# A change to a kernel

A Trainium2 kernel in Tile. Each change is traced through the code before it is run; then its result is given, and at the end why.

## The inputs

The reference program's inputs, by name, type and shape:

~~~text
x: float32 [2, 512, 1024]
ctx_4096: float32 [2, 1024, 1024]
L0_attn_Wq: float32 [1024, 1024]
L0_attn_Wk: float32 [1024, 256]
L0_attn_Wv: float32 [1024, 256]
L0_attn_Wo: float32 [1024, 1024]
L0_xattn_x1_scale: float32 [1]
L0_xattn_x1_zp: float32 [1]
L0_xattn_x2_scale: float32 [1]
L0_xattn_x2_zp: float32 [1]
L0_ffn_weight: float32 [1024, 1024]
L0_ffn_bias: float32 [1024]
~~~

## The kernel

This version passes the check below.

~~~python
from contextlib import ExitStack
import math
import concourse.bass as bass
import concourse.tile as tile
from concourse import mybir
from concourse.masks import make_identity
from concourse._compat import with_exitstack
F32 = mybir.dt.float32
F16 = mybir.dt.float16
BF16 = mybir.dt.bfloat16
I32 = mybir.dt.int32
I16 = mybir.dt.int16
U8 = mybir.dt.uint8
AF = mybir.ActivationFunctionType
ALU = mybir.AluOpType
AX = mybir.AxisListType
PSUM = bass.MemoryType.PSUM
ET = mybir.EngineType
ORDERED = {ET.PE, ET.Activation, ET.DVE, ET.Pool}
B, T, D = 2, 512, 1024
T_ = T
NS = 12
AW, R0, RA, RH, RL = 8.0, 8.9, 11.6, 12.8, 13.9
TB, TC = 19.0, 35.0
SPL, TRN, ROW = 11.3, 12.2, 12.5
PVT = (9.3, 10.2, 11.4, 12.3)
ADD = ((1, 10.0), (2, 11.6), (3, 12.5))
SUM = 13.8
FIN = (14.2, 14.8, 16.0, 17.0, 18.0, 18.8, 20.0)
NT = T // 128
KT = D // 128
NH, NKV, HD = 32, 8, 32
GS = NH // NKV
EPS = 1e-5
NEG = -3.0e38
@with_exitstack
def layer_kernel(
    ctx: ExitStack,
    tc: tile.TileContext,
    x: bass.AP,
    cx: bass.AP,
    wq: bass.AP,
    wk: bass.AP,
    wv: bass.AP,
    wo: bass.AP,
    s1: bass.AP,
    z1: bass.AP,
    s2: bass.AP,
    z2: bass.AP,
    fwt: bass.AP,
    fb: bass.AP,
    cosd: bass.AP,
    sind: bass.AP,
    out: bass.AP,
):
    nc = tc.nc
    V, A, G, PE = nc.vector, nc.scalar, nc.gpsimd, nc.tensor
    A.preload_act_table_set("natural_log_exp_and_others")
    cnt = [0]
    def mk(pool, shape, dt, tag, **k):
        cnt[0] += 1
        return pool.tile(list(shape), dt, tag=tag, name=f"{tag}_{cnt[0]}", **k)
    const = ctx.enter_context(tc.tile_pool(name="const", bufs=1))
    small = ctx.enter_context(tc.tile_pool(name="small", bufs=4))
    big = ctx.enter_context(tc.tile_pool(name="big", bufs=1))
    ps_s = ctx.enter_context(tc.tile_pool(name="ps_s", bufs=2, space=PSUM))
    ps_t = ctx.enter_context(tc.tile_pool(name="ps_t", bufs=2, space=PSUM))
    ps_v = ctx.enter_context(tc.tile_pool(name="ps_v", bufs=3, space=PSUM))
    ps_a = ctx.enter_context(tc.tile_pool(name="ps_a", bufs=1, space=PSUM))
    rawp = ctx.enter_context(tc.tile_pool(name="rawp", bufs=4))
    qsp = ctx.enter_context(tc.tile_pool(name="qsp", bufs=4))
    t1 = ctx.enter_context(tc.tile_pool(name="t1", bufs=1))
    identf = mk(const, [128, 128], F32, "identf")
    make_identity(nc, identf)
    ident16 = mk(const, [128, 128], F16, "ident16")
    V.tensor_copy(ident16, identf)
    identb = mk(const, [128, 128], BF16, "identb")
    V.tensor_copy(identb, identf)
    ones = mk(const, [128, 128], F32, "ones")
    V.memset(ones, 1.0)
    onesb = mk(const, [128, 128], BF16, "onesb")
    V.memset(onesb, 1.0)
    nmask = mk(const, [128, 128], BF16, "nmask")
    V.memset(nmask, 0.0)
    G.affine_select(nmask, nmask, pattern=[[-1, 128]], compare_op=ALU.is_ge, fill=NEG, base=0, channel_multiplier=1)
    cosb = mk(const, [128, T], F32, "cosb")
    sinb = mk(const, [128, T], F32, "sinb")
    ctxT = [mk(big, [128, 2, KT, T], F16, f"ctx{b}") for b in range(B)]
    def rstd_of(mv, n=128):
        v = mk(small, [128, 1], F32, "rs_v")
        V.tensor_scalar(v, mv[:, 1:2], EPS, None, ALU.add)
        ln = mk(small, [128, 1], F32, "rs_ln")
        A.activation(ln, v, AF.Ln)
        y = mk(small, [128, 1], F32, "rs_y")
        A.activation(y, ln, AF.Exp, scale=-0.5)
        t = mk(small, [128, 1], F32, "rs_t")
        V.tensor_tensor(t, y, y, ALU.mult)
        V.scalar_tensor_tensor(t, t, -0.5, v, ALU.mult, ALU.mult)
        r = mk(small, [128, 1], F32, "rs_r")
        V.scalar_tensor_tensor(r, t, 1.5, y, ALU.add, ALU.mult)
        return r
    def stats(xt):
        st = mk(small, [128, 2, 6], F32, "bnst")
        for i in range(2):
            V.bn_stats(st[:, i, :], xt[:, i * 512:(i + 1) * 512])
        mv = mk(small, [128, 2], F32, "bnmv")
        V.bn_aggr(mv, st)
        return mv, rstd_of(mv)
    def wload(src):
        sv = src.rearrange("(k p) n -> p k n", p=128)
        raws = []
        for h in range(2):
            raw = mk(rawp, [128, 4, 256], F32, "raw")
            nc.sync.dma_start(out=raw, in_=sv[:, 4 * h:4 * h + 4, :])
            raws.append(raw)
        return raws
    def wsplit(raws, hi, lo):
        ss = mk(small, [128, 2], F32, "w_ss")
        for h in range(2):
            A.activation(hi[:, 4 * h:4 * h + 4, :], raws[h], AF.Square, accum_out=ss[:, h:h + 1])
        tot = mk(ps_s, [128, 512], F32, "s")
        PE.matmul(tot[:, 0:2], lhsT=ones, rhs=ss, start=True, stop=True)
        n2 = mk(small, [128, 1], F32, "w_n2")
        V.tensor_reduce(n2, tot[:, 0:2], AX.X, ALU.add)
        V.tensor_scalar(n2, n2, 1e-36, 1e38, ALU.max, ALU.min)
        ln = mk(small, [128, 1], F32, "w_ln")
        A.activation(ln, n2, AF.Ln)
        p = mk(small, [128, 1], F32, "w_p")
        A.activation(p, ln, AF.Exp, scale=-0.5)
        cnt[0] += 1
        p2 = const.tile([128, 1], F32, tag=f"w_p2_{cnt[0]}", name=f"w_p2_{cnt[0]}")
        V.tensor_scalar(p2.bitcast(I32), p.bitcast(I32), 0x7F800000, None, ALU.bitwise_and)
        sg = mk(small, [128, 1], F32, "w_sg")
        V.tensor_scalar(sg, p2, 16384.0, None, ALU.mult)
        for h in range(2):
            hs = slice(4 * h, 4 * h + 4)
            A.activation(hi[:, hs, :], raws[h], AF.Copy, scale=sg)
            V.scalar_tensor_tensor(lo[:, hs, :], raws[h], sg, hi[:, hs, :], ALU.mult, ALU.subtract)
        return p2
    def wsplit_at(T, src, wf, done):
        st = {}
        def load():
            st["raws"] = wload(src())
            st["w"] = wf()
        def squares():
            hi = st["w"][0]
            ss = st["ss"] = mk(small, [128, 2], F32, "w_ss")
            for h in range(2):
                A.activation(hi[:, 4 * h:4 * h + 4, :], st["raws"][h], AF.Square, accum_out=ss[:, h:h + 1])
        def total():
            st["tot"] = mk(ps_s, [128, 512], F32, "s")
            PE.matmul(st["tot"][:, 0:2], lhsT=ones, rhs=st["ss"], start=True, stop=True)
        def clamp():
            n2 = st["n2"] = mk(small, [128, 1], F32, "w_n2")
            V.tensor_reduce(n2, st["tot"][:, 0:2], AX.X, ALU.add)
            V.tensor_scalar(n2, n2, 1e-36, 1e38, ALU.max, ALU.min)
        def root():
            ln = mk(small, [128, 1], F32, "w_ln")
            A.activation(ln, st["n2"], AF.Ln)
            st["p"] = mk(small, [128, 1], F32, "w_p")
            A.activation(st["p"], ln, AF.Exp, scale=-0.5)
        def power():
            cnt[0] += 1
            p2 = st["p2"] = const.tile([128, 1], F32, tag=f"w_p2_{cnt[0]}", name=f"w_p2_{cnt[0]}")
            V.tensor_scalar(p2.bitcast(I32), st["p"].bitcast(I32), 0x7F800000, None, ALU.bitwise_and)
            st["sg"] = mk(small, [128, 1], F32, "w_sg")
            V.tensor_scalar(st["sg"], p2, 16384.0, None, ALU.mult)
            done(p2)
        def high(h):
            A.activation(st["w"][0][:, 4 * h:4 * h + 4, :], st["raws"][h], AF.Copy, scale=st["sg"])
        def low(h):
            hs = slice(4 * h, 4 * h + 4)
            V.scalar_tensor_tensor(st["w"][1][:, hs, :], st["raws"][h], st["sg"], st["w"][0][:, hs, :], ALU.mult, ALU.subtract)
        at_(T - 4, load)
        at_(T, squares)
        at_(T + 2.2, total)
        at_(T + 2.4, clamp)
        at_(T + 2.6, root)
        at_(T + 2.8, power)
        for h in range(2):
            at_(T + 3.3 + h, lambda h=h: high(h))
            at_(T + 4.6 + h, lambda h=h: low(h))
    def mm3(ps, wh, wl, ah, al, kt, nk, wside):
        pairs = ((wh, ah), (wl, ah), (wh, al)) if wside else ((ah, wh), (al, wh), (ah, wl))
        for i, (l, r) in enumerate(pairs):
            PE.matmul(ps, lhsT=l, rhs=r, start=(kt == 0 and i == 0), stop=(kt == nk - 1 and i == 2))
    def run(ps):
        for p in ps:
            p()
    ev = []
    def at_(t, fn):
        ev.append((t, len(ev), fn))
    def flush():
        for _, _, fn in sorted(ev, key=lambda v: v[:2]):
            fn()
        ev.clear()
    woT = []
    so = []
    def wo_prep(T, h):
        def half():
            if len(woT) == h:
                woT.append(mk(xnp, [128, 2, KT, 512], F16, "big16"))
            return woT[h]
        def done(n, p):
            s = const.tile([128, 1], F32, tag=f"so{n}", name=f"so{n}")
            V.tensor_tensor(s, p, wsc["v"], ALU.mult)
            V.reciprocal(s, s)
            V.tensor_scalar(s, s, 2.0 ** -24, None, ALU.mult)
            so.append(s)
        for c in range(2):
            n = 2 * h + c
            cs = slice(c * 256, (c + 1) * 256)
            wsplit_at(T + 5 * c, lambda n=n: wo[:, n * 256:(n + 1) * 256],
                      lambda cs=cs: (half()[:, 0, :, cs], half()[:, 1, :, cs]), lambda p, n=n: done(n, p))
    wsc = {}
    sc = mk(const, [128, 4], F32, "sc")
    for i, a in enumerate((s1, z1, s2, z2)):
        nc.sync.dma_start(out=sc[:, i:i + 1], in_=a.partition_broadcast(128))
    inv = mk(const, [128, 2], F32, "inv")
    cc = mk(const, [128, 2], F32, "cc")
    cu = mk(const, [128, 2], U8, "cu")
    rr = mk(const, [128, 2], F32, "rr")
    ncc = mk(const, [128, 2], F32, "ncc")
    s12 = mk(const, [128, 4], F32, "s12")
    for i in range(2):
        V.reciprocal(inv[:, i:i + 1], sc[:, 2 * i:2 * i + 1])
        V.tensor_copy(cu[:, i:i + 1], sc[:, 2 * i + 1:2 * i + 2])
        V.tensor_copy(cc[:, i:i + 1], cu[:, i:i + 1])
        V.tensor_tensor(rr[:, i:i + 1], sc[:, 2 * i + 1:2 * i + 2], cc[:, i:i + 1], ALU.subtract)
    V.tensor_scalar(ncc, cc, -1.0, None, ALU.mult)
    V.tensor_tensor(s12[:, 0:1], sc[:, 0:1], sc[:, 2:3], ALU.mult)
    V.scalar_tensor_tensor(s12[:, 1:2], rr[:, 0:1], -1.0, s12[:, 0:1], ALU.mult, ALU.mult)
    V.scalar_tensor_tensor(s12[:, 2:3], rr[:, 1:2], -1.0, s12[:, 0:1], ALU.mult, ALU.mult)
    V.tensor_tensor(s12[:, 3:4], rr[:, 0:1], rr[:, 1:2], ALU.mult)
    V.scalar_tensor_tensor(s12[:, 3:4], s12[:, 3:4], float(D), s12[:, 0:1], ALU.mult, ALU.mult)
    NTI = B * NT
    x2s = {}
    tl_st = [{} for _ in range(NTI)]
    def t_wo(i, T=None):
        b, tt = divmod(i, NT)
        st = tl_st[i]
        cols = slice(tt * 128, (tt + 1) * 128)
        def begin():
            st["xr"] = mk(rawp, [128, D], F32, "raw")
            nc.sync.dma_start(out=st["xr"], in_=x[b, cols, :])
            st["rt"] = mk(const, [128, 1], F32, f"rt{i}")
            st["x1"] = mk(qsp, [128, D], F32, "qst")
        def mm(h, k):
            if k == 0:
                st["ps"] = mk(ps_v, [128, 512], F32, "v")
            mm3(st["ps"], woT[h][:, 0, k, :], woT[h][:, 1, k, :], ctxT[b][:, 0, k, cols], ctxT[b][:, 1, k, cols], k, KT, False)
        def evac(h):
            for j in range(2):
                js = slice(h * 512 + j * 256, h * 512 + (j + 1) * 256)
                V.scalar_tensor_tensor(st["x1"][:, js], st["ps"][:, j * 256:(j + 1) * 256], so[2 * h + j], st["xr"][:, js], ALU.mult, ALU.add)
        def norm():
            mv, r = stats(st["x1"])
            a1 = mk(small, [128, 2], F32, "a1")
            V.tensor_tensor(a1[:, 0:1], r, inv[:, 0:1], ALU.mult)
            V.tensor_tensor(a1[:, 1:2], mv[:, 0:1], a1[:, 0:1], ALU.mult)
            V.tensor_tensor(a1[:, 1:2], sc[:, 1:2], a1[:, 1:2], ALU.subtract)
            q1u = mk(t1, [128, D], U8, "q8")
            V.tensor_scalar(q1u, st["x1"], a1[:, 0:1], a1[:, 1:2], ALU.mult, ALU.add)
            st["q1"] = mk(t1, [128, D], BF16, "q16")
            rs = mk(small, [128, 1], F32, "rsum")
            A.activation(st["q1"], q1u, AF.Identity, bias=ncc[:, 0:1], accum_out=rs)
            V.tensor_scalar(st["rt"], rs, s12[:, 2:3], s12[:, 3:4], ALU.mult, ALU.add)
        def turn():
            tp = mk(ps_s, [128, KT, 128], BF16, "s")
            for k in range(KT):
                PE.transpose(tp[:, k, :], st["q1"][:, k * 128:(k + 1) * 128], identb)
            st["q1T"] = mk(t1, [128, KT, 128], BF16, "q1T", bufs=3)
            A.activation(st["q1T"], tp, AF.Copy)
        if T is None:
            begin()
            for h in range(2):
                for k in range(KT):
                    mm(h, k)
                evac(h)
            norm()
            turn()
            return
        at_(T - 6, begin)
        for h in range(2):
            for k in range(KT):
                at_(T + 4 * h + 0.5 * k, lambda h=h, k=k: mm(h, k))
            at_(T + 4 * h + 4, lambda h=h: evac(h))
        at_(T + 8.5, norm)
        at_(T + 13, turn)
    xnp = ctx.enter_context(tc.tile_pool(name="xnp", bufs=2))
    with ExitStack() as at:
        kvp = at.enter_context(tc.tile_pool(name="kvp", bufs=1))
        wp = at.enter_context(tc.tile_pool(name="wp", bufs=2))
        rp = at.enter_context(tc.tile_pool(name="rp", bufs=2))
        pp = at.enter_context(tc.tile_pool(name="pp", bufs=2))
        kst = mk(kvp, [98, B, NKV, T], F16, "kst")
        G.memset(kst[96:98], 32768.0)
        vt = mk(kvp, [128, B, NT, NKV * HD], F32, "vt")
        xn = {}
        xts = []
        def xload():
            for j in range(B * NT):
                xt = mk(pp, [128, D], F32, "p1", bufs=2) if j % 4 < 2 else mk(qsp, [128, D], F32, "qst")
                b, tt = divmod(j, NT)
                nc.sync.dma_start(out=xt, in_=x[b, tt * 128:(tt + 1) * 128, :])
                xts.append(xt)
                yield
        def ln_tile(b, tt):
            if tt == 0:
                xn[b] = mk(xnp, [128, 2, KT, T], F16, "big16")
            xt = xts[b * NT + tt]
            mv, r = stats(xt)
            r10 = mk(small, [128, 1], F32, "r10")
            V.tensor_scalar(r10, r, 1024.0, None, ALU.mult)
            V.tensor_scalar(xt, xt, mv[:, 0:1], r10, ALU.subtract, ALU.mult)
            cols = slice(tt * 128, (tt + 1) * 128)
            for h in range(2):
                tp = mk(ps_s, [128, 4, 128], F32, "s")
                for j in range(4):
                    k = h * 4 + j
                    PE.transpose(tp[:, j, :], xt[:, k * 128:(k + 1) * 128], identf)
                ks = slice(h * 4, h * 4 + 4)
                A.activation(xn[b][:, 0, ks, cols], tp, AF.Copy)
                V.tensor_tensor(xn[b][:, 1, ks, cols], tp, xn[b][:, 0, ks, cols], ALU.subtract)
        def rope_mul(ps, st, i):
            if i == 0:
                st["u"] = mk(rp, [128, T_], F32, "ro_u")
                st["t"] = mk(rp, [128, T_], F32, "ro_s")
            u, t = st["u"], st["t"]
            if i == 0:
                V.tensor_tensor(t[0:64, :], ps[64:128, :], sinb[64:128, :], ALU.mult)
            elif i == 1:
                V.tensor_tensor(t[64:128, :], ps[0:64, :], sinb[0:64, :], ALU.mult)
            else:
                V.tensor_tensor(u, ps, cosb, ALU.mult)
        def rope_add(st):
            G.tensor_tensor(st["u"], st["u"], st["t"], ALU.add)
        def rope_hi(st):
            st["hl"] = mk(rp, [128, 2, T], F16, "ro_hl")
            A.copy(st["hl"][:, 0, :], st["u"])
        def rope_lo(st):
            V.tensor_tensor(st["hl"][:, 1, :], st["u"], st["hl"][:, 0, :], ALU.subtract)
        def wtile(pool=wp, tag="w_hl"):
            hl = mk(pool, [128, 2, KT, 256], F16, tag)
            return hl[:, 0], hl[:, 1]
        def vproj(b, tt, W):
            ps = mk(ps_v, [128, 512], F32, "v")
            for k in range(KT):
                cols = slice(tt * 128, (tt + 1) * 128)
                mm3(ps[:, 0:256], W[0][:, k, :], W[1][:, k, :], xn[b][:, 0, k, cols], xn[b][:, 1, k, cols], k, KT, False)
            A.activation(vt[:, b, tt, :], ps[:, 0:256], AF.Copy, scale=2.0 ** -14)
        def proj_at(T, dt, b, wf, c, pool, tag, fin, sp=1.0):
            st = {}
            cs = slice(c * 128, (c + 1) * 128)
            def piece(k, i):
                if k == 0 and i == 0:
                    st["ps"] = mk(pool, [128, 512], F32, tag)
                w = wf()
                l = w[0 if i != 1 else 1][:, k, cs]
                r = xn[b][:, 0 if i < 2 else 1, k, :]
                PE.matmul(st["ps"], lhsT=l, rhs=r, start=(k == 0 and i == 0), stop=(k == KT - 1 and i == 2))
            for k in range(KT):
                for i in range(3):
                    at_(T + dt * (k + i / 3), lambda k=k, i=i: piece(k, i))
            e = T + dt * KT - AW
            for i in range(3):
                at_(e + R0 + sp * i, lambda i=i: rope_mul(st["ps"], st, i))
            d = 2 * (sp - 1)
            at_(e + d + RA, lambda: rope_add(st))
            at_(e + d + RH, lambda: rope_hi(st))
            at_(e + d + RL, lambda: rope_lo(st))
            at_(e + d + RL + 0.1, lambda: fin(st["hl"]))
        def kproj_at(T, dt, b, c):
            def fin(hl):
                gs = slice(4 * c, 4 * c + 4)
                for j in range(3):
                    nc.sync.dma_start(out=kst[32 * j:32 * j + 32, b, gs, :], in_=hl[:, j // 2, :])
            proj_at(T, dt, b, lambda: Wk, c, ps_t, "t", fin)
        def stage_a(T, dt, u):
            g, b = units[u]
            def fin(hl):
                qst = un[u]["qst"] = mk(qsp, [98, GS, T_], F16, "qst")
                for j in range(3):
                    nc.sync.dma_start(out=qst[32 * j:32 * j + 32, :, :], in_=hl[:, j % 2, :])
            proj_at(T, dt, b, lambda: W[g // 2], g % 2, ps_a, "a", fin)
        def vproj_at(T, b, tt):
            st = {}
            def mm():
                st["ps"] = mk(ps_v, [128, 512], F32, "v")
                for k in range(KT):
                    cols = slice(tt * 128, (tt + 1) * 128)
                    mm3(st["ps"][:, 0:256], Wv[0][:, k, :], Wv[1][:, k, :], xn[b][:, 0, k, cols], xn[b][:, 1, k, cols], k, KT, False)
            at_(T, mm)
            at_(T + 2.2, lambda: A.activation(vt[:, b, tt, :], st["ps"][:, 0:256], AF.Copy, scale=2.0 ** -14))
        def stage_b(T, u, sp=1.0):
            g, b = units[u]
            st = un[u]
            st["nm"] = None
            def tile_(j, qt, n, per, h0):
                if j == 0:
                    st["nm"] = mk(small, [128, GS, NT], F32, "nm")
                ps = st["s", j] = mk(ps_s, [128, 512], F32, "s")
                pv = ps[:, 0:per * n].rearrange("p (h n) -> p h n", n=n)
                for h in range(per):
                    PE.matmul(pv[:, h, :], lhsT=st["qst"][0:96, h0 + h, qt * 128:(qt + 1) * 128], rhs=kst[0:96, b, g, 0:n], start=True, stop=False)
                    PE.matmul(pv[:, h, n - 128:n], lhsT=identb, rhs=nmask, start=False, stop=True)
            def reduce_(j, qt, n, per, h0):
                pv = st["s", j][:, 0:per * n].rearrange("p (h n) -> p h n", n=n)
                V.tensor_reduce(st["nm"][:, h0:h0 + per, qt], pv, AX.X, ALU.max, negate=True)
            def split():
                nm = st["nm"].rearrange("p a b -> p (a b)")
                r = st["r"] = mk(small, [128, 2, GS * NT], F16, "rhl")
                V.tensor_scalar(r[:, 0, :], nm, 2.0 ** -15, None, ALU.mult)
                V.scalar_tensor_tensor(r[:, 1, :], nm, 2.0 ** -15, r[:, 0, :], ALU.mult, ALU.subtract)
            def turn():
                st["tp"] = mk(ps_s, [128, 128], F16, "s")
                PE.transpose(st["tp"][0:32, :], st["r"].rearrange("p a b -> p (a b)"), ident16)
            def rows():
                rt = mk(small, [32, 128], F16, "rt")
                A.copy(rt, st["tp"][0:32, :])
                nc.sync.dma_start(out=st["qst"][96:98, :, :], in_=rt)
            j = 0
            for qt in (3, 2, 1, 0):
                n = 128 * (qt + 1)
                per = 512 // n if qt < 2 else 1
                for h0 in range(0, GS, per):
                    a = (j, qt, n, per, h0)
                    at_(T + sp * j, lambda a=a: tile_(*a))
                    at_(T + sp * j + 0.5, lambda a=a: reduce_(*a))
                    j += 1
            e = T + (sp - 1) * j
            at_(e + SPL, split)
            at_(e + TRN, turn)
            at_(e + ROW, rows)
        def stage_c(T, u):
            g, b = units[u]
            st = un[u]
            def tile_(j, kc, q0, n, per, h0):
                ps = st["t", j] = mk(ps_t, [128, 512], F32, "t")
                sv = ps[:, 0:per * n].rearrange("p (h n) -> p h n", n=n)
                for h in range(per):
                    PE.matmul(sv[:, h, :], lhsT=kst[0:98, b, g, q0:q0 + 128], rhs=st["qst"][0:98, h0 + h, q0:T_], start=True, stop=True)
            def exp_(j, kc, q0, n, per, h0):
                if h0 == 0:
                    st["p", kc] = mk(pp, [128, GS, n], F32, f"p{kc}", bufs=2 if kc < 2 else 1)
                sv = st["t", j][:, 0:per * n].rearrange("p (h n) -> p h n", n=n)
                A.activation(st["p", kc][:, h0:h0 + per, :], sv, AF.Exp, scale=W[g // 2, "c"])
            def select(kc):
                d = st["p", kc][:, :, 0:128]
                G.affine_select(d, d, pattern=[[0, GS], [1, 128]], compare_op=ALU.is_ge, fill=0.0, base=0, channel_multiplier=-1)
            def pv(kc):
                q0 = 128 * kc
                if kc == 0:
                    st["pv"] = mk(ps_v, [128, 512], F32, "v")
                for h in range(GS):
                    PE.matmul(st["pv"][32 * h:32 * h + 32, q0:T_], lhsT=vt[:, b, kc, 32 * g:32 * g + 32], rhs=st["p", kc][:, h, :],
                              start=(kc == 0), stop=(kc == NT - 1), tile_position=(0, 32 * h))
            def add(kc):
                q0 = 128 * kc
                G.tensor_tensor(st["p", 0][:, :, q0:T_], st["p", 0][:, :, q0:T_], st["p", kc], ALU.add)
            def sums():
                st["sp"] = mk(ps_v, [128, 512], F32, "v")
                for h in range(GS):
                    PE.matmul(st["sp"][32 * h:32 * h + 32, :], lhsT=ones[:, 0:32], rhs=st["p", 0][:, h, :], start=True, stop=True, tile_position=(0, 32 * h))
            def inv_a():
                st["cn"] = mk(rp, [128, 512], F32, "ro_n", bufs=1)
                A.activation(st["cn"], st["sp"], AF.Ln)
            def inv_b():
                st["y"] = mk(rp, [128, 512], F32, "ro_y", bufs=1)
                A.activation(st["y"], st["cn"], AF.Exp, scale=-1.0)
            def n1():
                V.tensor_tensor(st["cn"], st["sp"], st["y"], ALU.mult)
            def n2():
                V.scalar_tensor_tensor(st["y"], st["cn"], -2.0, st["y"], ALU.add, ALU.mult)
            def n3():
                V.scalar_tensor_tensor(st["cn"], st["pv"], -1.0, st["y"], ALU.mult, ALU.mult)
            def hi_():
                A.copy(ctxT[b][:, 0, g, :], st["cn"])
            def lo_():
                V.tensor_tensor(ctxT[b][:, 1, g, :], st["cn"], ctxT[b][:, 0, g, :], ALU.subtract)
            j = 0
            for kc in range(NT):
                q0 = 128 * kc
                n = T_ - q0
                per = 512 // n if kc > 1 else 1
                for h0 in range(0, GS, per):
                    a = (j, kc, q0, n, per, h0)
                    at_(T + j + 0.6, lambda a=a: tile_(*a))
                    at_(T + j + 0.9, lambda a=a: exp_(*a))
                    j += 1
            for kc, t in enumerate((4.3, 8.3, 10.3, 11.3)):
                at_(T + t, lambda kc=kc: select(kc))
            for kc, t in enumerate(PVT):
                at_(T + t, lambda kc=kc: pv(kc))
            for kc, t in ADD:
                at_(T + t, lambda kc=kc: add(kc))
            at_(T + SUM, sums)
            for d, fn in zip(FIN, (inv_a, inv_b, n1, n2, n3, hi_, lo_)):
                at_(T + d, fn)
        units = []
        for g in range(NKV):
            units.append((g, 0))
            if g:
                units.append((g - 1, 1))
        units.append((NKV - 1, 1))
        un = [{} for _ in units]
        NU = len(units)
        W = {}
        def qprep_at(T, gc):
            def done(pq):
                cs = const.tile([128, 1], F32, tag=f"cs{gc}", name=f"cs{gc}")
                t = mk(small, [128, 1], F32, "cst")
                V.tensor_tensor(t, pq, wsc["k"], ALU.mult)
                V.reciprocal(cs, t)
                V.tensor_scalar(cs, cs, 2.0 ** -20 / math.sqrt(HD), None, ALU.mult)
                W[gc, "c"] = cs
            def tile_():
                W[gc] = wtile()
                return W[gc]
            wsplit_at(T, lambda: wq[:, gc * 256:(gc + 1) * 256], tile_, done)
        xl = xload()
        next(xl)
        Wv = wtile(pp, "p0")
        rv = wload(wv)
        next(xl)
        next(xl)
        Wk = wtile(pp, "p0")
        rk = wload(wk)
        next(xl)
        nc.sync.dma_start(out=cosb, in_=cosd)
        nc.sync.dma_start(out=sinb, in_=sind)
        wsc["v"] = wsplit(rv, *Wv)
        ln_tile(0, 0)
        ln_tile(0, 1)
        wsc["k"] = wsplit(rk, *Wk)
        ln_tile(0, 2)
        ln_tile(0, 3)
        for _ in xl:
            pass
        for tt in range(NT):
            vproj_at(tt, 0, tt)
        kproj_at(4, 0.5, 0, 0)
        qprep_at(4, 0)
        stage_a(9, 0.5, 0)
        qprep_at(9, 1)
        flush()
        ms = tc.manual_schedule(engines=ORDERED)
        ms.__enter__()
        stage_a(-30, 0.5, 1)
        for tt in range(NT):
            at_(-30 + 2 * tt, lambda tt=tt: ln_tile(1, tt))
            vproj_at(-25 + 2 * tt, 1, tt)
        stage_b(-16, 0)
        kproj_at(-17, 0.5, 1, 0)
        kproj_at(-11, 0.5, 0, 1)
        stage_a(-7, 0.5, 2)
        kproj_at(-4, 0.5, 1, 1)
        for u in range(NU):
            stage_c(NS * u, u)
            if u:
                stage_b(NS * u - TC + TB, u)
            if u > 2:
                stage_a(NS * u - TC, AW / 8, u)
        for gc in (2, 3):
            last = units.index((2 * (gc - 2) + 1, 1))
            qprep_at(NS * last - TC + 9, gc)
        wo_prep(NS * 13 - TC + 9, 0)
        wo_prep(NS * 15 - TC + 9, 1)
        t_wo(0, NS * 13 + 22)
        t_wo(1, NS * 13 + 32)
        flush()
        ms.__exit__(None, None, None)
    tl = ctx.enter_context(tc.tile_pool(name="tl", bufs=1, reuse_waits="tile"))
    t2 = ctx.enter_context(tc.tile_pool(name="t2", bufs=1, reuse_waits="tile"))
    q2 = []
    colt = []
    def q2_prep(b):
        q = mk(tl, [128, KT, D], BF16, f"q2_{b}")
        q2.append(q)
        for c in range(4):
            cs = slice(c * 256, (c + 1) * 256)
            for h, raw in enumerate(wload(cx[b][:, cs])):
                u = mk(t2, [128, 4, 256], U8, "cv", bufs=3)
                V.tensor_scalar(u, raw, inv[:, 1:2], sc[:, 3:4], ALU.mult, ALU.add)
                if h:
                    A.activation(q[:, 4 * h:4 * h + 4, cs], u, AF.Identity, bias=ncc[:, 1:2])
                else:
                    G.tensor_scalar(q[:, 4 * h:4 * h + 4, cs], u, ncc[:, 1:2], 1.0, ALU.add, ALU.mult)
    def q2_cols(b):
        ct = mk(tl, [128, D], F32, "colt")
        colt.append(ct)
        for h in range(2):
            hs = slice(h * 512, (h + 1) * 512)
            ps = mk(ps_a, [128, 512], F32, "a")
            for k in range(KT):
                PE.matmul(ps, lhsT=onesb, rhs=q2[b][:, k, hs], start=(k == 0), stop=(k == KT - 1))
            A.activation(ct[:, hs], ps, AF.Copy, scale=s12[:, 1:2])
    fw = mk(tl, [128, KT, D], F16, "fw")
    bq = mk(tl, [128, D], I16, "bq")
    wmx = mk(const, [128, KT], F32, "wmx")
    xmx = mk(const, [128, NTI], F32, "xmx")
    def fw_prep():
        fbt = mk(rawp, [128, D], F32, "raw")
        nc.sync.dma_start(out=fbt, in_=fb.partition_broadcast(128))
        V.tensor_scalar(bq, fbt, 256.0, None, ALU.mult)
        for c in range(4):
            cs = slice(c * 256, (c + 1) * 256)
            for h, raw in enumerate(wload(fwt[:, cs])):
                w16 = mk(t2, [128, 4, 256], I16, "cw", bufs=2)
                V.tensor_scalar(w16, raw, 256.0, None, ALU.mult)
                V.tensor_reduce(wmx[:, 2 * c + h:2 * c + h + 1], w16, AX.XY, ALU.max, apply_absolute_value=True)
                if h:
                    A.copy(fw[:, 4 * h:4 * h + 4, cs], w16)
                else:
                    V.tensor_copy(fw[:, 4 * h:4 * h + 4, cs], w16)
    def t_xa(i):
        b, tt = divmod(i, NT)
        st = tl_st[i]
        if tt == 0:
            x2s[b] = mk(tl if b == 0 else big, [128, NT, D], F32, "x2s0" if b == 0 else "ctx0")
        x2 = st["x2"] = x2s[b][:, tt, :]
        V.scalar_tensor_tensor(st["x1"], st["x1"], st["rt"], colt[b], ALU.add, ALU.add)
        for h in range(2):
            hs = slice(h * 512, (h + 1) * 512)
            ps = mk(ps_t, [128, 512], F32, "t")
            for k in range(KT):
                PE.matmul(ps, lhsT=st["q1T"][:, k, :], rhs=q2[b][:, k, hs], start=(k == 0), stop=(k == KT - 1))
            V.scalar_tensor_tensor(x2[:, hs], ps, s12[:, 0:1], st["x1"][:, hs], ALU.mult, ALU.add)
        mv, r = stats(x2)
        r8 = mk(small, [128, 1], F32, "r8")
        V.tensor_scalar(r8, r, 256.0, None, ALU.mult)
        xq = mk(t1, [128, D], I16, "q8")
        V.tensor_scalar(xq, x2, mv[:, 0:1], r8, ALU.subtract, ALU.mult)
        V.tensor_reduce(xmx[:, i:i + 1], xq, AX.X, ALU.max, apply_absolute_value=True)
        xf = mk(t1, [128, D], F16, "q16")
        V.tensor_copy(xf, xq)
        tp = mk(ps_s, [128, KT, 128], F16, "s")
        for k in range(KT):
            PE.transpose(tp[:, k, :], xf[:, k * 128:(k + 1) * 128], ident16)
        st["xqT"] = mk(t2, [128, KT, 128], F16, "xqT", bufs=3)
        A.activation(st["xqT"], tp, AF.Copy)
    def t_ffn(i):
        b, tt = divmod(i, NT)
        st = tl_st[i]
        ot = mk(rawp, [128, D], F32, "raw")
        for h in range(2):
            hs = slice(h * 512, (h + 1) * 512)
            ps = mk(ps_v, [128, 512], F32, "v") if h else mk(ps_a, [128, 512], F32, "a")
            for k in range(KT):
                PE.matmul(ps, lhsT=st["xqT"][:, k, :], rhs=fw[:, k, hs], start=(k == 0), stop=(k == KT - 1))
            o1 = mk(t2, [128, 512], I16, "o1")
            A.activation(o1, ps, AF.Copy, scale=2.0 ** -8, bias=-255.0 / 512.0)
            V.tensor_tensor(o1, o1, bq[:, hs], ALU.add)
            V.scalar_tensor_tensor(ot[:, hs], o1, 2.0 ** -8, st["x2"][:, hs], ALU.mult, ALU.add)
        nc.sync.dma_start(out=out[b, tt * 128:(tt + 1) * 128, :], in_=ot)
    q2_prep(0)
    for i in range(2, NTI + 4):
        if i < NTI:
            t_wo(i)
        if i == 2:
            q2_cols(0)
            fw_prep()
            q2_prep(1)
        if i == 6:
            q2_cols(1)
        if 0 <= i - 2 < NTI:
            t_xa(i - 2)
        if 0 <= i - 4 < NTI:
            t_ffn(i - 4)
    fl = mk(small, [128, 2], F32, "fl")
    V.tensor_reduce(fl[:, 0:1], wmx, AX.X, ALU.max)
    V.tensor_reduce(fl[:, 1:2], xmx, AX.X, ALU.max)
    V.tensor_scalar(fl[:, 0:1], fl[:, 0:1], 63.0, None, ALU.is_gt)
    V.tensor_scalar(fl[:, 1:2], fl[:, 1:2], 2048.0, None, ALU.is_gt)
    fp = mk(ps_a, [128, 512], F32, "a")
    PE.matmul(fp[:, 0:2], lhsT=ones, rhs=fl, start=True, stop=True)
    fi = mk(small, [128, 1], I32, "fi")
    fs = mk(small, [128, 1], F32, "fs")
    V.tensor_reduce(fs, fp[:, 0:2], AX.X, ALU.add)
    V.tensor_copy(fi, fs)
    wide = nc.values_load(fi[0:1, 0:1], min_val=0, max_val=256)
    with tc.If(wide > 0):
        wh = mk(tl, [128, KT, D], BF16, "q2_0")
        wl = mk(tl, [128, KT, D], BF16, "q2_1")
        sA = mk(xnp, [128, 8, 512], F32, "big16")
        sB = mk(xnp, [128, 4, D], BF16, "big16")
        def wrap24(v, t, n=24):
            m = 2.0 ** n
            V.tensor_scalar(t, v, m / 2, -m, ALU.is_ge, ALU.mult)
            V.tensor_tensor(v, v, t, ALU.add)
            V.tensor_scalar(t, v, -m / 2, m, ALU.is_lt, ALU.mult)
            V.tensor_tensor(v, v, t, ALU.add)
        for c in range(4):
            cs = slice(c * 256, (c + 1) * 256)
            for h, raw in enumerate(wload(fwt[:, cs])):
                w16 = mk(t1, [128, D], I16, "q8")
                V.tensor_scalar(w16, raw.rearrange("p a b -> p (a b)"), 256.0, None, ALU.mult)
                ks = slice(4 * h, 4 * h + 4)
                r = mk(t2, [128, D], I16, "cw", bufs=2)
                V.tensor_scalar(r, w16, 2.0 ** -8, None, ALU.mult)
                rv_, wv_ = r.rearrange("p (a b) -> p a b", b=256), w16.rearrange("p (a b) -> p a b", b=256)
                V.tensor_copy(wh[:, ks, cs], rv_)
                V.scalar_tensor_tensor(wl[:, ks, cs], rv_, -256.0, wv_, ALU.mult, ALU.add)
        for i in range(NTI):
            b, tt = divmod(i, NT)
            x2 = x2s[b][:, tt, :]
            mv, r = stats(x2)
            r8 = mk(small, [128, 1], F32, "r8")
            V.tensor_scalar(r8, r, 256.0, None, ALU.mult)
            xq = mk(t1, [128, D], I16, "q8")
            V.tensor_scalar(xq, x2, mv[:, 0:1], r8, ALU.subtract, ALU.mult)
            xr_ = mk(t2, [128, D], I16, "cw", bufs=2)
            V.tensor_scalar(xr_, xq, 2.0 ** -8, None, ALU.mult)
            V.tensor_copy(sB[:, 0, :], xr_)
            V.scalar_tensor_tensor(sB[:, 1, :], xr_, -256.0, xq, ALU.mult, ALU.add)
            for j in range(2):
                tp = mk(ps_s, [128, KT, 128], BF16, "s")
                for k in range(KT):
                    PE.transpose(tp[:, k, :], sB[:, j, k * 128:(k + 1) * 128], identb)
                A.activation(sB[:, 2 + j, :], tp.rearrange("p a b -> p (a b)"), AF.Copy)
            ot = mk(rawp, [128, D], F32, "raw")
            for h in range(2):
                hs = slice(h * 512, (h + 1) * 512)
                acc = []
                for n, (j, w) in enumerate(((0, wh), (0, wl), (1, wh), (1, wl))):
                    ps = mk(ps_v, [128, 512], F32, "v") if n < 2 else mk(ps_t, [128, 512], F32, "t")
                    for k in range(KT):
                        PE.matmul(ps, lhsT=sB[:, 2 + j, k * 128:(k + 1) * 128], rhs=w[:, k, hs], start=(k == 0), stop=(k == KT - 1))
                    acc.append(ps)
                S, L, t, d = sA[:, 0, :], sA[:, 1, :], sA[:, 2, :], sA[:, 3, :]
                ri = sA[:, 4, :].bitcast(I32)
                V.tensor_scalar(ri, acc[0], 2.0 ** -16, None, ALU.mult)
                V.tensor_copy(S, ri)
                V.scalar_tensor_tensor(S, S, -65536.0, acc[0], ALU.mult, ALU.add)
                wrap24(S, t, 16)
                V.scalar_tensor_tensor(S, S, 256.0, acc[1], ALU.mult, ALU.add)
                wrap24(S, t)
                V.tensor_copy(L, acc[2])
                wrap24(L, t)
                V.tensor_tensor(S, S, L, ALU.add)
                wrap24(S, t)
                V.tensor_scalar(ri, acc[3], 2.0 ** -8, None, ALU.mult)
                V.tensor_copy(L, ri)
                V.scalar_tensor_tensor(d, L, -256.0, acc[3], ALU.mult, ALU.add)
                V.tensor_scalar(d, d, 0.0, None, ALU.is_lt)
                V.tensor_tensor(L, L, d, ALU.subtract)
                V.tensor_tensor(S, S, L, ALU.add)
                wrap24(S, t)
                o1 = mk(t2, [128, 512], I16, "o1")
                V.tensor_copy(o1, S)
                V.tensor_tensor(o1, o1, bq[:, hs], ALU.add)
                V.scalar_tensor_tensor(ot[:, hs], o1, 2.0 ** -8, x2[:, hs], ALU.mult, ALU.add)
            nc.sync.dma_start(out=out[b, tt * 128:(tt + 1) * 128, :], in_=ot)
def kernel(**inputs):
    import numpy as np
    import concourse.bacc as bacc
    from concourse.bass_utils import run_bass_kernel_spmd as run
    inv_freq = (np.float32(1.0) / np.power(np.float32(500000.0), np.arange(0, HD, 2, dtype=np.float32) / np.float32(HD))).astype(np.float32)
    freqs = (np.arange(T, dtype=np.float32)[:, None] * inv_freq[None, :]).astype(np.float32)
    cos = np.cos(freqs).T.astype(np.float32)
    sin = np.sin(freqs).T.astype(np.float32)
    down = np.float32(2.0 ** -14)
    cos_t = np.repeat(np.concatenate([cos, cos], 0), 4, axis=0) * down
    sin_t = np.repeat(np.concatenate([sin, -sin], 0), 4, axis=0) * down
    by_dim = lambda w: np.ascontiguousarray(np.asarray(w).reshape(D, -1, 4, HD).transpose(0, 1, 3, 2).reshape(D, -1))
    f = lambda n: np.ascontiguousarray(inputs[n])
    arrs = [
        ("x", f("x")), ("ctx", f("ctx_4096")), ("wq", by_dim(inputs["L0_attn_Wq"])), ("wk", by_dim(inputs["L0_attn_Wk"])), ("wv", f("L0_attn_Wv")),
        ("wo", f("L0_attn_Wo")), ("s1", f("L0_xattn_x1_scale")), ("z1", f("L0_xattn_x1_zp")), ("s2", f("L0_xattn_x2_scale")),
        ("z2", f("L0_xattn_x2_zp")), ("fwt", np.ascontiguousarray(np.asarray(inputs["L0_ffn_weight"]).T)), ("fb", f("L0_ffn_bias")),
        ("cos", cos_t), ("sin", sin_t),
    ]
    nc = bacc.Bacc("TRN2", target_bir_lowering=False, num_devices=1)
    arrays, args = {}, []
    for n, a in arrs:
        arrays[f"in_{n}_dram"] = a
        args.append(nc.dram_tensor(f"in_{n}_dram", a.shape, mybir.dt.from_np(a.dtype), kind="ExternalInput").ap())
    args.append(nc.dram_tensor("out_0_dram", (B, T, D), F32, kind="ExternalOutput").ap())
    with tile.TileContext(nc, schedule_with_timeline_sim=True) as tc:
        layer_kernel(tc, *args)
    r = run(nc, [arrays], core_ids=[0])
    return r.results[0]["out_0_dram"]
~~~

## The check

Each version is built for the chip and then run in the instruction-level simulator with its race detector on. The run must end, and the outputs must be finite and agree with the reference within bounds. A version can fail by a data race, a semaphore race, a deadlock, NaN or inf, wrong values, a read of memory that it has not written, or a refusal by the build. The simulator fills memory that was never written with NaN and refuses most reads of bytes that still belong to an earlier tile. Tile gives a tile its slot at its first write; tiles of one tag take their slots in the order in which the code first writes them, while other ready work may be reordered; a deadlock over slots is found when the kernel is built.

## Change 1, to the kernel above

~~~diff
--- before.py
+++ after.py
@@ -24,9 +24,9 @@
 TB, TC = 19.0, 35.0
 SPL, TRN, ROW = 11.3, 12.2, 12.5
 PVT = (9.3, 10.2, 11.4, 12.3)
-ADD = ((1, 10.0), (2, 11.6), (3, 12.5))
-SUM = 13.8
-FIN = (14.2, 14.8, 16.0, 17.0, 18.0, 18.8, 20.0)
+ADD = ((1, 13.0), (2, 15.9), (3, 18.0))
+SUM = 20.0
+FIN = (20.9, 21.5, 25.0, 26.0, 28.0, 28.9, 30.0)
 NT = T // 128
 KT = D // 128
 NH, NKV, HD = 32, 8, 32
~~~

### Trace

1. The diff has one hunk, three constants. `ADD` moves the Pool adds of `p1`, `p2`, `p3` into `p0` to T+13.0, 15.9, 18.0. `SUM` moves `sums` (PE, tag `v` in `ps_v`, bufs=3) from T+13.8 to T+20.0. `FIN` moves `inv_a`, `inv_b`, `n1`, `n2`, `n3`, `hi_`, `lo_` to T+20.9, 21.5, 25, 26, 28, 28.9, 30, touching `ro_n`, `ro_y`, tag `v` and `ctxT`. Shapes and operands do not change.

2. Do the adds outlive the `p` slots? `p2` is first written at T+8.9 with one slot; its last read is `add(2)` at T+15.9, and the next unit writes it at T+20.9. `p3`: written T+10.9, read until T+18.0, rewritten T+22.9. `p1` has two slots and is read until T+13; its slot returns at T+28.9. `p0` is read by `sums` at T+20 and its slot returns at T+24.9. `add(1)` at 13 follows `pv(0)` at 9.3, and each add follows its `select` (8.3, 10.3, 11.3). These lifetimes close.

3. Do `ro_n` and `ro_y`, one slot each, hold? `cn` lives T+20.9 to `lo_` at T+30; the next is at T+32.9. `y` lives T+21.5 to `n3` at T+28; the next is at T+33.5. Both close, `ro_n` with 2.9 units to spare.

4. Tag `v` in steady state: `pv0` at 9.3, `sp0` at 20, `pv1` at 21.3, `sp1` at 32, `pv2` at 33.3. `sp0` is released by `n1` at 25 and `pv0` by `n3` at 28, so `sp1` finds a slot. At most three are live, so units alone fit, but with no slot to spare from T+21.3 until T+25.

5. `t_wo` also takes `v`: `st["ps"] = mk(ps_v, [128, 512], F32, "v")`. `t_wo(0, NS * 13 + 22)` starts at 178. Live then: `pv13` (156+9.3, released 184), `sp13` (176, released 181), `pv14` (177.3, released 196). Its first matmul is a fourth tile, so PE waits for `n1` of unit 13 at 181 on DVE. That needs `sums` at 176 and `inv_b` at 177.5, both earlier on their engines; `evac(0)` comes at 182, after `n1`. This wait ends.

6. Does `t_wo(0)` read finished context? Group 7 of batch 0 is unit 13; `hi_` is at 184.9 and `lo_` at 186. `mm(0, 7)` is emitted at 178+3.5=181.5 and reads `ctxT[0][:, 0, 7, cols]`. No earlier line writes group 7 of that tile. Before the change the writes stood at 174.8 and 176. This is a read of unwritten bytes if execution gets that far.

7. `t_wo(1, NS * 13 + 32)` starts at 188. Unit 14 has T=168: `pv14` at 177.3, `sp14` at 188 (its event was appended earlier, so it sorts first), `n1` at 193, `n3` at 196. `t_wo(1)` opens its `v` tile at 188 and fills it with matmuls to 191.5; `evac(0)` is at 192. The second half of `t_wo(0)` is evacuated at 186, so its slot is gone. The three holders are `pv14`, `sp14` and the `t_wo(1)` tile.

8. Unit 15 has T=180 and emits `pv(0)` at 189.3, a fourth `v` tile. Who can release a slot? `sp14` needs `n1` at 193, `pv14` needs `n3` at 196, and the `t_wo(1)` tile needs `evac(0)` at 192. All are DVE instructions, and `ORDERED` lists `ET.PE` and `ET.DVE` under `manual_schedule`. DVE must pass `evac(0)` at 192 before `n1` at 193. `evac(0)` waits for `mm(0, 4)` to `mm(0, 7)` at 190 to 191.5, which stand behind `pv(0)` at 189.3 on PE. PE waits for DVE and DVE waits for PE.

9. Does another slot break the cycle? `ps_v` has three buffers, and the old `vproj` tiles ended before unit 0. Under the old constants `n1` and `n3` of unit 14 stood at 184 and 186, so two slots were free at 189.3. The cycle is new.

10. Two faults stand. The slot cycle in tag `v` follows from the ordered PE and DVE streams and is found while the kernel is built, before any simulated read. The unwritten `ctxT` read of step 6 would be met only in simulation. The forecast is a deadlock over the `ps_v` slots.

Verdict before the run: it deadlocks (chance of passing: 3 in 100).

### Result

The version deadlocked.

~~~text
DeadlockException: Deadlock detected!
Tile raw_906_4191 (needed by I-4192, InstDMACopy from kernel.py::114) is waiting for a slot of tag 'raw' of pool 'rawp' (bufs=4); all of that tag's slots are held by raw_846_3916, raw_901_4179, raw_902_4181, raw_905_4189.
Tile v_872_4017 (needed by I-4018, InstMatmult from kernel.py::456) is waiting for a slot of tag 'v' of pool 'ps_v' (bufs=3); all of that tag's slots are held by v_836_3843, v_867_3994, v_868_3999.
If the tiles on a line above must be live at the same time, raise bufs= for their tag or give some of them another tag.
  line 779, in kernel: with tile.TileContext(nc, schedule_with_timeline_sim=True) as tc:
~~~

## Why change 1 failed

Another version passed the same check. Against the failing version:

~~~diff
--- before.py
+++ after.py
@@ -247,7 +247,7 @@
             st["x1"] = mk(qsp, [128, D], F32, "qst")
         def mm(h, k):
             if k == 0:
-                st["ps"] = mk(ps_v, [128, 512], F32, "v")
+                st["ps"] = mk(ps_v, [128, 512], F32, "v") if T is None else mk(ps_a, [128, 512], F32, "a")
             mm3(st["ps"], woT[h][:, 0, k, :], woT[h][:, 1, k, :], ctxT[b][:, 0, k, cols], ctxT[b][:, 1, k, cols], k, KT, False)
         def evac(h):
             for j in range(2):
@@ -283,10 +283,10 @@
         at_(T - 6, begin)
         for h in range(2):
             for k in range(KT):
-                at_(T + 4 * h + 0.5 * k, lambda h=h, k=k: mm(h, k))
-            at_(T + 4 * h + 4, lambda h=h: evac(h))
-        at_(T + 8.5, norm)
-        at_(T + 13, turn)
+                at_(T + 5.4 * h + 0.5 * k, lambda h=h, k=k: mm(h, k))
+            at_(T + 5.4 * h + 4.2, lambda h=h: evac(h))
+        at_(T + 10.5, norm)
+        at_(T + 14, turn)
     xnp = ctx.enter_context(tc.tile_pool(name="xnp", bufs=2))
     with ExitStack() as at:
         kvp = at.enter_context(tc.tile_pool(name="kvp", bufs=1))
@@ -566,8 +566,8 @@
             qprep_at(NS * last - TC + 9, gc)
         wo_prep(NS * 13 - TC + 9, 0)
         wo_prep(NS * 15 - TC + 9, 1)
-        t_wo(0, NS * 13 + 22)
-        t_wo(1, NS * 13 + 32)
+        t_wo(0, NS * 13 + 31)
+        t_wo(1, NS * 13 + 42)
         flush()
         ms.__exit__(None, None, None)
     tl = ctx.enter_context(tc.tile_pool(name="tl", bufs=1, reuse_waits="tile"))
~~~

The message names tag `v` of `ps_v` (bufs=3) and a matmul of `pv(kc)`. By tile numbers and event times the holders are very likely `pv` of unit 14 (v_836, T+9.3 = 177.3), `sums` of unit 14 (v_867, 188) and the first half of `t_wo(1)` (v_868, also 188, sorted after `sums`). v_872 is then `pv(0)` of unit 15 at 189.3.

`SUM` = 20.0 and `FIN` keep unit 14's tiles until `n1` at 193 and `n3` at 196. `manual_schedule(engines=ORDERED)` keeps the emitted order on PE and DVE. `evac(0)` of `t_wo(1)`, at 192, precedes both on DVE and needs `mm(0, 3)` to `mm(0, 7)` (189.5 to 191.5), which stand behind `pv(0)` on PE. PE waits for a slot and DVE waits for PE. The `raw` line is likely a consequence: the tile `xr` of `t_wo(1)` is held until `evac` runs.

The repair line `mk(ps_a, [128, 512], F32, "a")` takes the scheduled `t_wo` tiles out of tag `v`, which cures the cycle. The later starts `NS * 13 + 31` and `NS * 13 + 42` alone would not: `t_wo(0)` at 187 would still hold a `v` slot at 189.3. In the kernel before the change `n1` and `n3` stood at 184 and 186, so slots were free.

On a chip. The build stops while the instructions are being ordered, so no program exists and nothing reaches a chip.

The trace in hindsight. Step 8 decided it, and the four tiles it names fit the message. One count in it is short: "`mm(0, 4)` to `mm(0, 7)` at 190 to 191.5, which stand behind `pv(0)`" omits `mm(0, 3)`, at 188 + 1.5 = 189.5, also after 189.3. The cycle is unchanged.

Step 6's second fault is not run: the emitted order has `mm(0, 7)` at 181.5 and `hi_` of unit 13 at 184.9. The passing version does not have it, since `t_wo(0, NS * 13 + 31)` starts at 187 and its `mm(0, 7)` stands at 190.5, after `lo_` at 186.

The result settles that the slot cycle is met first, at build.

To carry over. When a release is moved later in a manually ordered schedule, count the live tiles of every user of that tag, and check whether a releasing instruction stands behind one that needs a matmul queued after the blocked allocation. Check too that readers of the delayed writes were moved with them.
